# A change to a kernel

A Trainium2 kernel in raw Bass. Each change is traced through the code before it is run; then its result is given, and at the end why.

## The inputs

The reference program's inputs, by name, type and shape:

~~~text
L0_attn_x: float32 [4, 1024, 128]
L0_attn_Wq: float32 [128, 128]
L0_attn_bq: float32 [128]
L0_attn_Wk: float32 [128, 128]
L0_attn_bk: float32 [128]
L0_attn_Wv: float32 [128, 128]
L0_attn_bv: float32 [128]
L0_attn_Wo: float32 [128, 128]
L0_attn_bo: float32 [128]
L0_attn_J_attn: float32 [16, 8, 8]
L0_attn_lambda_attn: float32 []
L0_ffn_centroids: float32 [8, 128]
L0_ffn_gamma: float32 [8, 128]
L0_ffn_beta: float32 [8, 128]
L0_ffn_W1: float32 [8, 512, 128]
L0_ffn_b1: float32 [8, 512]
L0_ffn_W2: float32 [8, 128, 512]
L0_ffn_b2: float32 [8, 128]
L0_c: float32 [4, 128]
L0_wmod: float32 [128, 768]
~~~

## The kernel

This version passes the check below. Parts that the changes do not touch are left out, as marked.

~~~python
import concourse.bass as bass
from concourse import mybir
from contextlib import ExitStack
F32 = mybir.dt.float32
BF16 = mybir.dt.bfloat16
I32 = mybir.dt.int32
ALU = mybir.AluOpType
ACT = mybir.ActivationFunctionType
AX = mybir.AxisListType
B, S, D = 4, 1024, 128
H, HD = 16, 8
E, FF = 8, 512
P = 128
TB = S // P
NT = B * TB
HG = 4
NG = H // HG
GROUPS = B * NG
HALF = 512
EPS = 1e-5
BIG = 1e30
FC = FF // P
BODY_ROWS = (B - 1) * S
PHASES = ((0, (BODY_ROWS + E * (P - 1)) // P, BODY_ROWS + P, 0),
          ((BODY_ROWS + E * (P - 1)) // P, (S + E * (P - 1)) // P, S + P, 0))
SPLIT = PHASES[0][1]
SLOT_TILES = SPLIT + PHASES[1][1]
assert (SPLIT, SLOT_TILES) == (31, 46)
ROW = 2 * HD
TERMS = 6
KROWS = ROW * TERMS
MROWS = KROWS + 3
VW = HD + 1
ROWW = 3 * D + 1
TOKEN = 2 * D
GATE = 2 * D + 1
SHORT_ROW = 2 * D + 2
SLOT_ROWS = (E * PHASES[0][2], E * PHASES[1][2])
U = 8
def build(nc, x, Wq, bq, Wk, bk, Wv, bv, Wo, bo, J, lam, cent, gamma, beta, W1, b1, W2, b2, c, wmod, out):
    ctx = ExitStack()
    with ctx:
        def sb(name, shape, dt=F32):
            return ctx.enter_context(nc.sbuf_tensor(name, shape, dt))
        def sem(name):
            return ctx.enter_context(nc.semaphore(name))
        def dram(name, shape, dt=F32):
            return nc.dram_tensor(name, shape, dt, kind="Internal").ap()
# ... lines 49 to 55 left out
        X = sb("X", [P, NT, D])
# ... lines 57 to 67 left out
        JL = sb("JL", [P, P])
# ... lines 69 to 74 left out
        MB = sb("MB", [P, B, 4, D])
# ... lines 76 to 83 left out
        HT = sb("HT", [P, S])
        OT = sb("OT", [P, 2, HALF])
# ... lines 86 to 92 left out
        SQ = lambda r, h: stacks[:, r, 0, h, :]
        SK = lambda r, h: stacks[:, r, 1, h, :]
        PT = Aap[:, 16384:24576].rearrange("p (r h q) -> p r h q", r=4, h=HG)
# ... lines 96 to 100 left out
        FB = 8192
        xs_halves = [Aap[:, at:at + U * ROWW] for at in (8192, 16384)]
        XS = [half.rearrange("p (r d) -> p r d", r=U)[:, k, :] for half in xs_halves for k in range(U)]
        XSI = [half.bitcast(I32).rearrange("p (r d) -> p r d", r=U)[:, k, :] for half in xs_halves for k in range(U)]
        NX = len(XS)
        FB += U * ROWW
        XT = Aap[:, FB:FB + 384].rearrange("p (r d) -> p r d", r=3)
        FB += 384
        HR = Aap[:, 12288:13824].rearrange("p (r d) -> p r d", r=3)
        YS = Aap[:, 13824:14848].rearrange("p (r d) -> p r d", r=U)
# ... lines 111 to 113 left out
        VA = Bap[:, 11264:11264 + TB * H * VW].rearrange("p (g t h w) -> p g t h w", g=NG, t=TB, h=HG)
# ... lines 115 to 117 left out
        XN = T32[:, 3, :].rearrange("p (t d) -> p t d", d=D)
        NUM, DEN, AT, H2f = (T32[:, k, :] for k in range(4))
        H2 = H2f.rearrange("p (t d) -> p t d", d=D)
        PAY = Bap[:, 5120:5120 + TB * ROWW].rearrange("p (t w) -> p t w", w=ROWW)
        PAYI = Bap[:, 5120:5120 + TB * ROWW].bitcast(I32).rearrange("p (t w) -> p t w", w=ROWW)
        WOG = sb("WOG", [P, B, D])
        triu = sb("triu", [P, P], BF16)
        onesb = sb("onesb", [P, P], BF16)
        after = sb("after", [P, P], BF16)
# ... lines 127 to 130 left out
        DENP = sb("DENP", [P, P])
# ... lines 132 to 146 left out
        PS = ctx.enter_context(nc.psum_tensor("PS", [P, 8, HALF], F32))
        ps2 = lambda k: PS[:, k:k + 2, :].rearrange("p a b -> p (a b)")
        (w_in, rows_in, bias_in, j_in, consts_ok, pool_chain, dve_chain, post_chain, cols_ps, cols_ok,
# ... lines 150 to 152 left out
         pv_ok, ot_ok, res_ok, bn_ok, den_in, den_ok, rden_out, num_in, at_ok, h2_ok, h2t_ok, best_ok,
         alpha_t, alpha_ok, pay_ok, oh_ok, slots_ok, pool_step, sorted_out, sent, pads_ok, w1_in, w2_in, w_tr, w_ev, w_out, beta_in, b1_step, b1_ok, w_back,
         tiles_ok, xsT_ps, xt_ok, w1_ok, h_ps, hr_ok, y_ps, ys_step, ys_ok, sp_turn, pads_out, ones_ok, route_chain, row_max, bias_ok, rows_step, x_stats, h_stats, moments_step, x_moments, h_moments, x_normed, h_scaled, act_used, lnt_ok, rows_made, act_turn, last_sums, last_adds, last_norms, silu3_ok, mb_ok, r1_ok, mid_ok, parts0_q, parts0_k, b1_in, first_ones) = [sem(n) for n in (
            "w_in rows_in bias_in j_in consts_ok pool_chain dve_chain post_chain cols_ps cols_ok silu_e silu_ok "
# ... lines 157 to 159 left out
            "rden_out num_in at_ok h2_ok h2t_ok best_ok alpha_t alpha_ok pay_ok oh_ok slots_ok pool_step sorted_out sent "
            "pads_ok w1_in w2_in w_tr w_ev w_out beta_in b1_step b1_ok w_back tiles_ok xsT_ps xt_ok w1_ok h_ps hr_ok y_ps ys_step ys_ok sp_turn pads_out ones_ok route_chain row_max bias_ok rows_step x_stats h_stats moments_step x_moments h_moments x_normed h_scaled act_used lnt_ok rows_made act_turn last_sums last_adds last_norms silu3_ok mb_ok r1_ok mid_ok parts0_q parts0_k b1_in first_ones").split()]
        stack_in = [sem(f"stack_in{g}") for g in range(NG)]
        values_in = [sem(f"values_in{g}") for g in range(NG)]
# ... lines 164 to 168 left out
        UNITS = [(qc, kb) for qc in range(2) for kb in range(4 * qc + 4)]
        NU = len(UNITS)
        DIAG = [u for u, (qc, kb) in enumerate(UNITS) if kb >= 4 * qc]
        HALF_END = {max(u for u, (qc, _) in enumerate(UNITS) if qc == q): q for q in range(2)}
        LAG = 2
        W_PARTS = 4
        SB_, EB, MB_ = 3, 4, 2
        CHUNKS = [((0,), 4), ((0, 1, 2, 3), 0), ((1,), 4), ((0, 1), 2), ((2,), 4), ((0, 1), 3), ((3,), 4), ((2, 3), 2),
# ... lines 177 to 179 left out
        NM = len(CHUNKS)
        EARLY = 6
        STEPS = 33
# ... lines 183 to 185 left out
        SEQ = [("m", 1, k) for k in range(EARLY, NM)] + [("m", 2, 0), ("m", 2, 1), ("T", 1, 0)] + \
              [("m", 2, k) for k in range(2, EARLY)]
        PREP = ("X0", "X1", "Q0", "Q1", "K0", "K1", "V0", "V1", "J0", "J1")
        PREP_AT = tuple(10 + (37 * k) // 20 for k in range(len(PREP)))
        FIRST = [("P", 0, PREP.index(step)) for step in ("X0", "X1", "K0", "K1", "Q0", "Q1", "J0", "J1", "V0", "V1")] + [("m", 0, k) for k in range(NM)] + \
                [("m", 1, 0), ("m", 1, 1), ("T", 0, 0)] + [("m", 1, k) for k in range(2, EARLY)]
        SLOT_COST = [70 * (kb >= 4 * qc) + (HALF - max(0, kb - 4 * qc) * P) * 0.87 for qc, kb in UNITS for h in range(HG)]
        POST = ("O0", "O1", "H0", "H1", "S", "C")
        LEAD = -1400
        NEWTON = 3
        MOMENTS, POOL_MOMENTS = 5 + 3 * NEWTON, 6 + 4 * NEWTON
        POST_AT = {0: ((12, "D", "denominators"),),
# ... lines 198 to 201 left out
        NORMS_AT = dict(middle=dict(x=(2, 0), h=(3, 0)), last=dict(x=(1, 2), h=(2, 0)))
        POST_LAST = {0: ((10, "D", "denominators"), (24, "D", "attended"), (26, "R", "O0"), (27, "D", "stats_x0"), (28, "R", "O1"),
                         (29, "D", "stats_x1")),
                     1: tuple((at + 1, kind, k) for at, kind, k in POST_AT[2]), 2: POST_AT[3] + ((9, "D", "pads"),), 3: ((0, "D", "table"),)}
        STATS_AT = {2: ((13, "D", ("stats_b", 2)),), 3: ((13, "D", ("stats_b", 3)),)}
        D_COST = {("stats_b", b_): 1600 for b_ in (2, 3)} | dict(denominators=870, attended=1090, stats_x0=800, stats_x1=800, norm_x0=800, norm_x1=800, scale_h=1090,
                      shift_h=1090, stats_h0=800, stats_h1=800, norm_h0=800, norm_h1=800, weigh=80)
        R_COST = dict(O0=(580, 872), O1=(580, 872), H0=(250, 548), H1=(250, 548), S=(130, 640), C=(300, 500))
        P_COST = dict(X=(250, 548), Q=(250, 858), K=(250, 858), V=(770, 872), J=(250, 858))
        def item_cost(g, n, kind, k, prep):
            dve, pe_ = (D_COST.get(k, 110), 0) if kind == "D" else R_COST[k] if kind == "R" else P_COST[PREP[k][0]] if kind == "P" else \
                (1000, 213) if kind == "T" else (150 + chunk_cols(k) * 1.04 + (180 if CHUNKS[k][1] >= 4 else 0) + (250 if k == NM - 1 else 0),
                               chunk_cols(k) * 0.42 + (len(CHUNKS[k][0]) * 65 if CHUNKS[k][1] < 4 else 0))
            return dve, pe_
        BEST_IN = dict(middle=2, last=1)
        def schedule(prep, post, last):
            groups, n = [], 0
            for g in range(NG):
                seq = list(SEQ)
                extra = [(at, "P", k) for k, at in enumerate(PREP_AT)] if g == 0 and prep else []
                extra += post.get(g, ())
                for at, kind, k in reversed(sorted(extra, key=lambda it: it[0])):
                    seq.insert(min(len(seq), at * len(SEQ) // STEPS), (kind, 0, k))
                seq = [it for it in seq if not last or g + it[1] < NG]
                cost = [item_cost(g, m, kind, k, prep) for m, (kind, _, k) in enumerate(seq)]
                early = 0.82 if last and g == NG - 2 else 1.0
                pace = early * (sum(SLOT_COST) + sum(c[1] for c in cost)) / max(1, sum(c[0] for c in cost))
                slots, clock, m = [], 0, 0
                for i in range(NU * HG):
                    clock += SLOT_COST[i]
                    while m < len(seq) and (sum(c[0] for c in cost[:m]) * pace <= clock + LEAD or i == NU * HG - 1):
                        clock += cost[m][1]
                        slots.append(i)
# ... lines 235 to 241 left out
        BODIES = dict(first=schedule(True, STATS_AT, False), middle=schedule(True, POST_AT, False), last=schedule(False, POST_LAST, True))
        N0 = len(FIRST)
        PER = BODIES["middle"][1]
        N1 = N0 + BODIES["first"][1]
        N_END = N1 + (B - 2) * PER + BODIES["last"][1]
        BY_ACT = {body: [it[2] == "P" and PREP[it[5]][0] in "XQKJ" or it[2] == "R" and it[5] in ("H0", "H1")
                         for items in groups for it in items if it[2] != "D"] for body, (groups, _) in BODIES.items()}
        ACT_PER = {body: sum(by) for body, by in BY_ACT.items()}
        DVE_PER = {body: len(by) - sum(by) for body, by in BY_ACT.items()}
        N_END_DVE = N0 + DVE_PER["first"] + (B - 2) * DVE_PER["middle"] + DVE_PER["last"]
        def use(body, b, i):
            return N0 + i if body == "first" else N1 + (b - 1) * PER + i
        def dve_use(body, b, i):
            return (N0 if body == "first" else N0 + DVE_PER["first"] + (b - 1) * DVE_PER["middle"]) + i - sum(BY_ACT[body][:i])
        def act_use(body, b, i):
            return (0 if body == "first" else ACT_PER["first"] + (b - 1) * ACT_PER["middle"]) + sum(BY_ACT[body][:i])
        def banks(seq):
            at, had, out_ = 0, [None] * 4, []
            for i, (kind, k) in enumerate(seq):
                wide = 2 if kind == "m" and wide_chunk(k) or k == "C" else 1
                at += at % wide
                mine = [(at + w) % 4 for w in range(wide)]
                out_.append((mine[0], [had[m] for m in mine]))
                for m in mine:
                    had[m] = i
                at += wide
            return out_
        BANKS = {body: banks([(it[2], it[5]) for items in groups for it in items if it[2] != "D"])
                 for body, (groups, _) in BODIES.items()}
        FIRST_BANKS = banks([(kind, k) for kind, _, k in FIRST])
        TAIL_BANKS = ((0, None), (1, None), (0, 0), (1, 1), (0, 2), (0, 4))
        CLAMPED = "the table holds sums of flags and rows that a minimum keeps inside the regions"
        TILES = range(SLOT_TILES)
        GULPS = [(n, min(n + U, end)) for first, end in ((0, SPLIT), (SPLIT, SLOT_TILES)) for n in range(first, end, U)]
        gulp_at = {n: m for n, m in GULPS}
        TURNS, UPS = 3, 2
        R_AT = {6: ("O0", "O1"), 15: ("H0", "H1"), 17: ("S",), 19: ("C",)}
        ACT_AT = {18: "sigmoid"}
        POOL_AT = {15: 0, 16: 1, 17: 2, 18: 3, 19: 4, 22: 6}
        spread = lambda name, n0, at, per, n1=MOMENTS: tuple((at + (n - n0) // per, (name, n)) for n in range(n0, n1))
        TAIL = ((0, "denominators"), (5, "attended"), (6, "O0"), (6, "stats_x0"), (7, "O1"), (7, "stats_x1")) + \
# ... lines 283 to 287 left out
        TAIL_AT = {}
        for n_, step_ in TAIL:
            TAIL_AT.setdefault(n_, []).append(step_)
        def freed(body, b, i):
            before = BANKS[body][i][1]
            dve_was = [m for m in before if m is not None and not BY_ACT[body][m]]
            act_was = [m for m in before if m is not None and BY_ACT[body][m]]
            dve_value = dve_use(body, b, max(dve_was)) + 1 + MB_ if dve_was else dve_use(body, b, 0) + MB_ if None in before else None
            act_value = act_use(body, b, max(act_was)) + 1 if act_was else act_use(body, b, 0) if None in before and body != "first" else None
            return dve_value, act_value
        def first_freed(i):
            before = [m for m in FIRST_BANKS[i][1] if m is not None]
            return (max(before) + 1 + MB_ if before else None), None
        def unit_of(body, g, kind, k):
            return next(it[1] for it in BODIES[body][0][g] if it[2] == kind and it[5] == k) // HG + 1
        T_FIRST = FIRST.index(("T", 0, 0))
        assert (NU * HG) % SB_ == 0 and NU % EB == 0
        TENSORS = ((0, q_parts, 0), (2, k_parts, HD), (1, k_parts, 0), (3, q_parts, HD))
        PARTS_OUT = 12 * 16
        POS0_NUM, POS0_DEN = [next(n for n, it in enumerate(TENSORS) if it[0] == k) for k in (0, 1)]
        POS0 = {1: 0, 2: 1, 0: 2, 3: 3}
        AT_ROOT_X = 1
        AT_NORM_X = AT_ROOT_X + MOMENTS
        AT_SCALE = AT_NORM_X + 2
        AT_STATS_H, AT_ROOT_H = AT_SCALE + 1, AT_SCALE + 2
        AT_NORM_H = AT_ROOT_H + MOMENTS
        x_tile = lambda b: lambda t: X[:, bass.ds(b * TB + t, 1), :].rearrange("p a d -> p (a d)")
        h_tile = lambda t: H2[:, t, :]
        row_tile = lambda t: PAY[:, t, 0:D]
        @block.sync
        def _(sp):
            sp.dma_start(X[:, 0:TB, :], x[0].rearrange("(t p) d -> p t d", p=P)).then_inc(x_in[0], 16)
            for n, w in enumerate((Wq, Wk, Wv, Wo)):
                sp.dma_start(wraw[:, n, :], w).then_inc(w_in, 16)
            sp.dma_start(wm[:, :], wmod).then_inc(w_in, 16)
            sp.dma_start(Jr[:, :], J.rearrange("h r c -> (h r) c")).then_inc(j_in, 16)
            for b in range(1, B):
                sp.dma_start(X[:, b * TB:(b + 1) * TB, :], x[b].rearrange("(t p) d -> p t d", p=P)).then_inc(x_in[b], 16)
            def ones(r):
                sp.dma_start(stacks[KROWS:MROWS, r, 1, :, :], onesb[0:(MROWS - KROWS) * 32, :]).then_inc(first_ones if r < 2 else ones_ok, 16)
            sp.wait_ge(consts_ok, 1)
            ones(0)
            ones(1)
            sp.dma_start(W1r.rearrange("p (e c) d -> p e (c d)", e=E), W1.rearrange("e (p c) d -> p e (c d)", c=FC)).then_inc(w1_in, 16)
            sp.dma_start(Aap[:, 20480:24576].rearrange("p (e f) -> p e f", e=E), W2.rearrange("e d n -> d e n")).then_inc(w2_in, 16)
            Q_ROWS = ((0, 0, 3), (3, 0, 2), (5, 0, 1))
            K_ROWS = ((0, 0, 1), (1, 0, 1), (2, 0, 1), (3, 1, 1), (4, 1, 1), (5, 2, 1))
            def load_side(b, g, side):
                src, terms = ((q_parts, Q_ROWS), (k_parts, K_ROWS))[side]
                for t, j, n in terms:
                    sp.dma_start(stacks[t * ROW:(t + n) * ROW, g, side, :, :],
                                 src[bass.ds(b, 1), g * HG:(g + 1) * HG, j:j + n, :, :].rearrange("a h j r q -> (a j r) h q"))\
                        .then_inc(stack_in[g], 16)
            def load_group(b, g):
                load_side(b, g, 0)
                load_side(b, g, 1)
                load_values(g)
            def load_values(g):
                sp.dma_start(Vs[:, g, :], VA[:, g, :, :, :].rearrange("p t h w -> p (t h w)"))\
                    .then_inc(values_in[g], 16)
            def send_maxima(g, index):
                sp.wait_ge(max_used, index + 1 + MB_)
                sp.dma_start(stacks[KROWS:MROWS, g, 0, :, :].rearrange("r h (t q) -> r (h t) q", t=TB), mrow[HG * TB:P, :]).then_inc(m_in, 16)
            def store_half(b, g, half):
                sp.wait_ge(ot_ok, (b * NG + g) * 2 + half + 2)
                sp.dma_start(o_raw[bass.ds(b, 1), g, :, half * HALF:(half + 1) * HALF].rearrange("a p q -> (a p) q"),
                             OT[:, half, :]).then_inc(ot_out[half], 16)
            def store_parts(b, n):
                k, dst, off = TENSORS[n]
                sp.wait_ge(split_ok, b * 4 + n - 3)
                for j in range(3):
                    sp.dma_start(dst[bass.ds(b, 1), :, j, off:off + HD, :].rearrange("a h r q -> (a h) r q"),
                                 T16[:, k, j, :]).then_inc(parts_out, 16)
            def prepared(b):
                sp.wait_ge(parts_out, b * PARTS_OUT)
                sp.sem_inc(stored, 1)
                sp.wait_ge(va_ok, b + 1)
            for n in (1, 2):
                k, dst, off = TENSORS[n]
                sp.wait_ge(split0_ok, POS0[n] + 1)
                for j in range(3):
                    sp.dma_start(dst[0, :, j, off:off + HD, :], T16[:, k, j, :]).then_inc(parts0_k, 16)
            sp.wait_ge(parts0_k, PARTS_OUT // 2)
            load_side(0, 0, 1)
            sp.wait_ge(parts0_q, PARTS_OUT // 2)
            load_side(0, 0, 0)
            sp.wait_ge(va_ok, 1)
            load_values(0)
            load_group(0, 1)
            for k in range(2):
                sp.wait_ge(w_ev, 8 * k + 8)
                sp.dma_start(w_turned[:, k * E * FF:(k + 1) * E * FF], WTs[:, k * E * FF:(k + 1) * E * FF]).then_inc(w_out, 16)
            send_maxima(0, T_FIRST)
            sp.wait_ge(w_out, 32)
            for g in range(2, NG):
                ones(g)
                load_group(0, g)
            def by_head(b):
                return o_raw[bass.ds(b, 1), :, :, :].rearrange("a g (h r) q -> (a g h) r q", h=HG)
            def load_denominators(b):
                for half in range(2):
                    sp.wait_ge(ot_out[half], ((b + 1) * NG + 1) * 16)
                sp.dma_start(DENP[:, :], by_head(b)[:, HD, :].rearrange("k (t q) -> k t q", t=TB)).then_inc(den_in, 16)
            def store_reciprocals(b):
                sp.wait_ge(den_ok, b + 1)
                sp.dma_start(r_den[bass.ds(b, 1), :, :].rearrange("a h (t q) -> (a h t) q", t=TB), DENP[:, :]).then_inc(rden_out, 16)
            def load_numerators(b):
                if b >= B - 2:
                    sp.wait_ge(stored, B)
                    sp.wait_ge(sent, b + 1)
                else:
                    sp.wait_ge(split_ok, b * 4 + 4 + POS0_NUM + 1)
                sp.dma_start(NUM[:, :], by_head(b)[:, 0:HD, :]).then_inc(num_in, 16)
            def load_reciprocals(b):
                sp.wait_ge(rden_out, (b + 1) * 16)
                if b < B - 2:
                    sp.wait_ge(split_ok, b * 4 + 4 + POS0_DEN + 1)
                sp.dma_start(DEN[:, :], r_den[bass.ds(b, 1), :, :].rearrange("a h (o q) -> (a h) o q", o=1).to_broadcast([H, HD, S]))\
                    .then_inc(num_in, 16)
            def attention(b, body):
                for g in range(NG):
                    if body != "last" and g == 1:
                        if body == "middle":
                            load_reciprocals(b - 1)
                        for n in (1, 2, 3):
                            store_parts(b + 1, n)
                    store_half(b, g, 0)
                    if body != "first" and g == 0:
                        store_reciprocals(b - 1)
                    if body == "last" and g == 0:
                        load_numerators(b - 1)
                        load_reciprocals(b - 1)
                    if body != "last" or g + 1 < NG:
                        t_use = next(it[0] for it in BODIES[body][0][g] if it[2] == "T")
                        send_maxima((g + 1) % NG, dve_use(body, b, t_use))
                    if g == 1 and body != "last":
                        prepared(b + 1)
                    if body == "last" and g == 2:
                        begin(0)
                    if body == "middle" and g == 0:
                        load_numerators(b - 1)
                    if body != "last" and g == 0:
                        store_parts(b + 1, 0)
                    store_half(b, g, 1)
                    if body == "last" and g == 2:
                        sp.wait_ge(pv_ok, (b * NG + g + 1) * NU + EB)
                        for n in range(U):
                            load_tile(n)
                    if body != "last" and g == NG - 1:
                        load_denominators(b)
                    if body != "last" and g:
                        for place in (0, 1) if g == 1 else (g,):
                            sp.wait_ge(pv_ok, (b * NG + place + 1) * NU + EB)
                            load_group(b + 1, place)
                    if body == "last" and g < 2:
                        for k in range(W_PARTS):
                            sp.wait_ge(pv_ok, (b * NG + g + 1) * NU + EB + k)
                            part = slice(k * E * FF // W_PARTS, (k + 1) * E * FF // W_PARTS)
                            sp.dma_start((W1T, W2T)[g][:, part], w_turned[:, g * E * FF:(g + 1) * E * FF][:, part]).then_inc(w_back, 16)
            tile_rows = {}
            def read_rows(n):
                if n in gulp_at:
                    _, got = nc.values_load_multi_w_load_instructions(tile_row[0:1, n:gulp_at[n]], engines=[mybir.EngineType.SP], min_val=0,
                                                                      max_val=SLOT_ROWS[n >= SPLIT] - P, skip_runtime_bounds_check_because=CLAMPED)
                    for k, value in enumerate(got):
                        tile_rows[n + k] = value
            def begin(phase):
                first, tiles, region, offset = PHASES[phase]
                sp.wait_ge(pads_ok, phase + 1)
                for e in range(E):
                    pad = sp.value_load(pad_slot[0:1, e:e + 1], min_val=0, max_val=SLOT_ROWS[phase] - P)
                    wide = (ROWW, SHORT_ROW)[phase]
                    sp.dma_start((by_expert, last_by_expert)[phase][bass.ds(pad, P), :], pad_row[:, 0:wide]).then_inc(pads_out, 16)
                sp.wait_ge(tiles_ok, phase + 1)
                read_rows(first)
                sp.wait_ge(pads_out, (phase + 1) * E * 16)
                sp.wait_ge(sorted_out, (NT - TB, NT)[phase] * 16)
            def load_tile(n):
                if n not in tile_rows:
                    read_rows(n)
                wide = ROWW if n < SPLIT else SHORT_ROW
                sp.dma_start(XS[n % NX][:, 0:wide], (by_expert, last_by_expert)[n >= SPLIT][bass.ds(tile_rows[n], P), :]).then_inc(xs_in[n % NX], 16)
            attention(0, "first")
            for b in range(1, B - 1):
                attention(b, "middle")
            attention(B - 1, "last")
            sp.wait_ge(pv_ok, GROUPS * NU + EB)
            for n in (8, 9, 10):
                load_tile(n)
            load_denominators(B - 1)
            sp.wait_ge(stored, B)
            sp.wait_ge(sent, B)
            load_numerators(B - 1)
            for n in (11, 12, 13):
                load_tile(n)
            store_reciprocals(B - 1)
            for n in (14, 15):
                load_tile(n)
            load_reciprocals(B - 1)
            for n in range(NX, SLOT_TILES):
                if n == SPLIT:
                    begin(1)
                sp.wait_ge(y_out[n % U], (n - NX) // U * 16 + 16)
                load_tile(n)
        @block.gpsimd
        def _(pool):
            g = nc.gpsimd
            g.memset(ident[:, :], 0.0)
            g.memset(zero[:, :], 0.0)
            g.memset(mask[:, :], 0.0)
            g.memset(triu[:, :], 1.0)
            g.memset(onesb[:, :], 1.0)
            g.memset(after[:, :], 0.0)
            g.memset(of_head[:, :], 1.0)
            g.iota(iotai[:, 0:48], [[1, 48]], base=0, channel_multiplier=0)
            g.iota(iotai[:, 48:48 + NT + 1], [[P, NT + 1]], base=0, channel_multiplier=0)
            g.iota(iotai[:, 81:82], [[0, 1]], base=0, channel_multiplier=1)
            g.iota(token[:, :], [[P, NT]], base=0, channel_multiplier=1)
            g.memset(pad_row[:, 0:TOKEN], 0.0)
            g.memset(pad_row[:, GATE:ROWW], 0.0)
            g.iota(pad_row[:, TOKEN:GATE].bitcast(I32), [[0, 1]], base=B * S, channel_multiplier=1).then_inc(pool_chain, 1)
            pool.wait_ge(pool_chain, 1)
            g.affine_select(out=ident[:, :], in_=ident[:, :], compare_op=ALU.not_equal, fill=1.0, base=0,
                            pattern=[[-1, P]], channel_multiplier=1)
            g.affine_select(out=of_head[:, :], in_=of_head[:, :], compare_op=ALU.is_ge, fill=0.0, base=0,
                            pattern=[[-HD, H]], channel_multiplier=1)
            g.affine_select(out=mask[:, S - P:S], in_=mask[:, S - P:S], compare_op=ALU.is_ge, fill=-BIG, base=0,
                            pattern=[[-1, P]], channel_multiplier=1)
            g.affine_select(out=after[:, :], in_=after[:, :], compare_op=ALU.is_ge, fill=-BIG, base=0,
                            pattern=[[1, P]], channel_multiplier=-1)
# ... lines 518 to 527 left out
            def split(b, n, done_sem):
                k = TENSORS[n][0]
                pool.wait_ge(first_ok, b * 4 + n + 1)
                a = T32[:, k, :]
                g.tensor_tensor(a, a, T16[:, k, 0, :], ALU.subtract).then_inc(split_step, 1)
                done = b * 8 - 8 + 2 * n
                pool.wait_ge(split_step, done + 1)
                g.tensor_tensor(T16[:, k, 1, :], a, zero[:, 0:1].to_broadcast([P, S]), ALU.add).then_inc(split_step, 1)
                pool.wait_ge(split_step, done + 2)
                g.tensor_tensor(T16[:, k, 2, :], a, T16[:, k, 1, :], ALU.subtract).then_inc(done_sem, 1)
# ... lines 538 to 560 left out
            def residual(b):
                pool.wait_ge(xn_ok, b + 1)
                xb = X[:, bass.ds(b * TB, TB), :]
                g.tensor_tensor(xb, xb, ga_bo[:, bass.ds(b, 1), :].to_broadcast([P, TB, D]), ALU.add).then_inc(res_ok, 1)
            def split_batch(b):
                residual(b)
                for n in range(len(TENSORS)):
                    split(b, n, split_ok)
# ... lines 569 to 594 left out
            def later_rows():
                at = slice(2 * TB, NT)
                pool.wait_ge(bn_ok, B)
                for n in range(POOL_MOMENTS):
                    pool_moment(n, lambda k: lnt[:, k, at], stat[:, at, :], 1).then_inc(rows_step, 1)
                    pool.wait_ge(rows_step, n + 1)
                pool.sem_inc(lnt_ok, 1)
            def moments(b, which, stats_ok, moments_ok):
                pool.wait_ge(stats_ok, b + 1)
                for n in range(POOL_MOMENTS):
                    ins = pool_moment(n, lambda k: ln2[:, k, :], stat2, 8)
                    if n == POOL_MOMENTS - 1:
                        ins.then_inc(moments_ok, 1)
                        return
                    ins.then_inc(moments_step, 1)
                    pool.wait_ge(moments_step, (b * 2 + which) * (POOL_MOMENTS - 1) + n + 1)
            def scale_shift(b):
                over = lambda k: MB[:, bass.ds(b, 1), k, :].to_broadcast([P, TB, D])
                pool.wait_ge(x_normed, b + 1)
                g.tensor_tensor(H2, H2, over(2), ALU.mult).then_inc(h_scaled, 1)
                pool.wait_ge(h_scaled, b + 1)
                g.tensor_tensor(H2, H2, over(1), ALU.add).then_inc(h2_ok, 1)
            def row_sums(b):
                over = lambda k: MB[:, bass.ds(b, 1), k, :].to_broadcast([P, TB, D])
                pool.wait_ge(stored, min(b + 3, B))
                pool.wait_ge(h2_ok, b + 1)
                g.tensor_tensor(PAY[:, :, D:2 * D], H2, over(3), ALU.mult).then_inc(pool_step, 1)
                moments(b, 1, h_stats, h_moments)
                pool.wait_ge(pool_step, b * 4 + 1)
                g.tensor_tensor(PAY[:, :, D:2 * D], PAY[:, :, D:2 * D], X[:, bass.ds(b * TB, TB), :], ALU.add).then_inc(pool_step, 1)
                g.tensor_tensor(PAYI[:, :, TOKEN], token[:, bass.ds(b * TB, TB)], iotai[:, 0:1].to_broadcast([P, TB]), ALU.add)\
                    .then_inc(pool_step, 1)
            def row_factors(b):
                over = lambda k: MB[:, bass.ds(b, 1), k, :].to_broadcast([P, TB, D])
                pool.wait_ge(alpha_ok, b + 1)
                g.tensor_tensor(PAY[:, :, GATE:ROWW], rs[:, 2, :].unsqueeze(2).to_broadcast([P, TB, D]), over(3), ALU.mult)\
                    .then_inc(pool_step, 1)
            def scatter_rows(b, group):
                pool.wait_ge(pool_step, b * 4 + 4)
                pool.wait_ge(slots_ok, b + 1)
                pool.wait_ge(pay_ok, b + 1)
                pool.sem_inc(rows_made, 1)
                for t in range(TB):
                    pool.wait_ge(pv_ok, group * NU + EB + 2 + t)
                    g.indirect_dma_start(by_expert, bass.IndirectOffsetOnAxis(ap=slot[:, t:t + 1], axis=0), PAY[:, t, :], None)\
                        .then_inc(sorted_out, 16)
            def send_rows(b, group):
                moments(b, 0, x_stats, x_moments)
                scale_shift(b)
                row_sums(b)
                row_factors(b)
                scatter_rows(b, group)
                pool.wait_ge(sorted_out, (b + 1) * TB * 16)
                pool.sem_inc(sent, 1)
# ... lines 649 to 695 left out
        def _(act):
# ... lines 697 to 715 left out
            def tanh_q(b):
                act.wait_ge(q32_ok, b + 1)
                if b > 0:
                    act.wait_ge(stored, b)
                a.activation(T32[:, 4, :], T32[:, 0, :], ACT.Tanh, scale=HD ** 0.5).then_inc(tanh_ok, 1)
            def first_q(b):
                if b > 1:
                    act.wait_ge(sent, b - 1)
                a.activation(T16[:, 0, 0, :], T32[:, 0, :], ACT.Copy).then_inc(first_ok, 1)
            def tanh_k(b):
                act.wait_ge(k32_ok, b + 1)
                a.activation(T32[:, 2, :], T32[:, 1, :], ACT.Tanh)
            def first_tanh_k(b):
                a.activation(T16[:, 2, 0, :], T32[:, 1, :], ACT.Tanh).then_inc(first_ok, 1)
            def first_k(b):
                a.activation(T16[:, 1, 0, :], T32[:, 1, :], ACT.Copy).then_inc(first_ok, 1)
            def first_j(b):
                act.wait_ge(j32_ok, b + 1)
                a.activation(T16[:, 3, 0, :], T32[:, 3, :], ACT.Copy).then_inc(first_ok, 1)
            def sigmoid(b):
                act.wait_ge(best_ok, b + 1)
                a.activation(rs[:, 1, :], rs[:, 0, :], ACT.Tanh, scale=0.5).then_inc(alpha_t, 1)
            def norm_rows(b, t):
                if t == 0:
                    act.wait_ge(stored, b)
                    act.wait_ge(lnt_ok, min(b, 2))
                    if b > 1:
                        act.wait_ge(rows_made, b - 1)
                row = lambda k: lnt[:, k, bass.ds(b * TB + t, 1)]
                last = a.activation(XN[:, t, :], X[:, bass.ds(b * TB + t, 1), :].rearrange("p a d -> p (a d)"), ACT.Identity, bias=row(1), scale=row(7))
                if t == TB - 1:
                    last.then_inc(xn_ok, 1)
            def evacuated(b, kind, step, bank, index, done):
# ... lines 749 to 763 left out
                if half:
                    act.wait_ge(act_used, done)
                    act.sem_inc(dict(X=ht_ok, Q=q32_ok, K=k32_ok, J=j32_ok, H=h2t_ok)[what], 1)
            def post_norm(b, dst, src, first, moments_ok):
                act.wait_ge(moments_ok, b + 1)
                for t in range(first, first + 4):
                    last = a.activation(dst(t), src(t), ACT.Identity, bias=ln2[:, 8, t:t + 1], scale=ln2[:, 7, t:t + 1])
                return last
            def norm_x0(b):
                post_norm(b, h_tile, x_tile(b), 0, x_moments)
            def norm_x1(b):
                post_norm(b, h_tile, x_tile(b), 4, x_moments).then_inc(x_normed, 1)
            def norm_h0(b):
                post_norm(b, row_tile, h_tile, 0, h_moments)
            def norm_h1(b):
                post_norm(b, row_tile, h_tile, 4, h_moments).then_inc(pay_ok, 1)
            def act_steps(body):
                steps = {}
                if body != "last":
                    for t in range(TB):
                        steps.setdefault((0, t // 2), []).append((1 + 2 * (t % 2), lambda b, t=t: norm_rows(b, t), 1))
                    for k, which in ((3, (tanh_q, first_q)), (5, (tanh_k, first_tanh_k, first_k)), (9, (first_j,))):
                        for n, step in enumerate(which):
                            assert unit_of(body, 0, "P", k) + (n + 1) // 2 < NU
                            steps.setdefault((0, unit_of(body, 0, "P", k) + (n + 1) // 2), []).append((1 if n % 2 else 3, step, 1))
                if body != "first":
                    g = BEST_IN[body]
                    steps.setdefault((g, min(NU - 1, unit_of(body, g, "D", ("best", 0)))), []).append((3, sigmoid, -1))
# ... lines 792 to 796 left out
            def middle0(n):
                k = TENSORS[n][0]
                act.wait_ge(r1_ok, POS0[n] + 1)
                a.activation(T16[:, k, 1, :], T32[:, k, :], ACT.Copy).then_inc(mid_ok, 1)
# ... lines 801 to 819 left out
            def evacuate(b, g, half):
                act.wait_ge(pv_ok, (b * NG + g) * NU + max(u for u in HALF_END if HALF_END[u] == half) + 1 + EB)
                act.wait_ge(ot_out[half], (b * NG + g + 1) * 16)
                a.activation(OT[:, half, :], PS[:, 7, :], ACT.Copy).then_inc(ot_ok, 1)
            def attention(b, body):
                steps = act_steps(body)
                for g in range(NG):
                    uses = [it for it in BODIES[body][0][g] if it[2] != "D"]
                    mine = {}
                    for m, it in enumerate(uses):
                        if BY_ACT[body][it[0]]:
                            shared = m + 1 < len(uses) and uses[m + 1][1] == it[1]
                            mine.setdefault(it[1] if shared else min(NU * HG - 1, it[1] + 1), []).append(it)
                    for u, (qc, kb) in enumerate(UNITS):
# ... lines 834 to 846 left out
                        if u == LAG + 3:
                            evacuate(b, g, 0)
                        if u == LAG - 1 and g:
                            evacuate(b, g - 1, 1)
                if body == "last":
                    begin_tiles()
                evacuate(b, NG - 1, 1)
            def begin_tiles():
                act.wait_ge(tiles_ok, 1)
                act.wait_ge(w_back, 2 * W_PARTS * 16)
                read_experts(0)
                weights(0)
            expert = {}
            def read_experts(n):
                if n == SPLIT:
                    act.wait_ge(tiles_ok, 2)
                if n in gulp_at:
                    _, got = nc.values_load_multi_w_load_instructions(tile_e[0:1, n:gulp_at[n]], engines=[mybir.EngineType.Activation], min_val=0,
                                                                      max_val=E - 1, skip_runtime_bounds_check_because=CLAMPED)
                    for k, value in enumerate(got):
                        expert[n + k] = value
            def weights(n):
                if n >= 3:
                    act.wait_ge(h_ps, n - 2)
                a.activation(W1C[n % 3], W1T[:, bass.ds(expert[n] * FF, FF)], ACT.Copy).then_inc(w1_ok, 1)
            attention(0, "first")
            for b in range(1, B - 1):
                attention(b, "middle")
            attention(B - 1, "last")
            def hidden(n):
                act.wait_ge(h_ps, n + 1)
                if n >= 3:
                    act.wait_ge(y_ps, n - 2)
                for k in range(FC):
                    last = a.activation(HR[:, n % 3, k * P:(k + 1) * P], PS[:, 3 + n % 2, k * P:(k + 1) * P], ACT.Relu,
                                        bias=b1p[:, bass.ds(expert[n] * FC + k, 1)])
                last.then_inc(hr_ok, 1)
# ... lines 884 to 894 left out
        def _(pe):
# ... lines 896 to 911 left out
            def modulations():
                pe.wait_ge(silu_ok, 1)
                for b in range(B):
                    last = mm(PS[:, 4 + b, :], silu_b[:, b, :], wm[:, 2 * D:6 * D], start=True, stop=True)
                last.then_inc(mod_ps, 1)
            def project(b, step, bank):
# ... lines 918 to 933 left out
                else:
                    start = b == 0
                    if start and step == "K0":
                        pe.wait_ge(modT_ok, 1)
                    if step == ("K0" if start else "Q0"):
# ... lines 939 to 1002 left out
            def turn_weights(k):
                if k % 8 == 0:
                    pe.wait_ge((w1_in, w2_in)[k // 8], 16)
                if k == 0:
                    pe.wait_ge(mb_ok, 1)
                if k >= 4:
                    pe.wait_ge(w_ev, k - 3)
                for j in range(4):
                    last = t_.transpose(PS[:, 4 + k % 4, j * P:(j + 1) * P], W1r[:, k * 4 + j, :] if k < 8 else W2r[:, k - 8, j, :], ident[:, :])
                last.then_inc(w_tr, 1)
            turned_weights = 0
            for i, (kind, ahead, k) in enumerate(FIRST):
                maximum(kind, ahead, k, first_freed(i), FIRST_BANKS[i][0], 0, ahead)
                if i == len(PREP) - 1:
                    modulations()
                for _ in range(6 if i == len(PREP) - 1 else 1 if i >= len(PREP) and turned_weights < 16 else 0):
                    turn_weights(turned_weights)
                    turned_weights += 1
# ... lines 1021 to 1036 left out
            def attention(b, body):
                trail = []
                for g in range(NG):
                    gi = b * NG + g
                    todo = BODIES[body][0][g]
                    for u, (qc, kb) in enumerate(UNITS):
                        if u == 0:
                            pe.wait_ge(m_in, (gi + 1) * 16)
                            if body == "first" and g == 2:
                                pe.wait_ge(ones_ok, 2 * 16)
                        off = max(0, kb - 4 * qc) * P
                        for h in range(HG):
# ... lines 1049 to 1056 left out
                            last.then_inc(s_ps, 1)
                            for i, _, kind, place, ahead, k in [it for it in todo if it[1] == n and it[2] != "D"]:
                                maximum(kind, place, k, freed(body, b, i), BANKS[body][i][0],
                                        b + {"P": 1, "R": -1}.get(kind, (g + ahead) // NG), gi + ahead)
# ... lines 1061 to 1063 left out
                for g, u in trail:
                    products(b, g, u)
            attention(0, "first")
            for b in range(1, B - 1):
                attention(b, "middle")
            attention(B - 1, "last")
            def tail(k):
                bank, before = TAIL_BANKS[k]
                maximum("R", 0, POST[k], (N_END_DVE + MB_ + (0 if before is None else before + 1), None), bank, B - 1, 0)
# ... lines 1073 to 1075 left out
            def read_experts(n):
                if n == SPLIT:
                    pe.wait_ge(tiles_ok, 2)
                if n in gulp_at:
                    _, got = nc.values_load_multi_w_load_instructions(tile_e[0:1, n:gulp_at[n]], engines=[mybir.EngineType.PE], min_val=0,
                                                                      max_val=E - 1, skip_runtime_bounds_check_because=CLAMPED)
                    for k, value in enumerate(got):
                        expert[n + k] = value
            def turn(n):
                pe.wait_ge(xs_in[n % NX], (n // NX + 1) * 16)
                if n >= 2:
                    pe.wait_ge(xt_ok, n - 1)
                t_.transpose(PS[:, (2, 5)[n % 2], 0:P], XS[n % NX][:, 0:D], ident[:, :]).then_inc(xsT_ps, 1)
            def up(n):
                pe.wait_ge(xt_ok, n + 1)
                pe.wait_ge(w1_ok, n + 1)
                if n >= 2:
                    pe.wait_ge(hr_ok, n - 1)
                for k in range(FC):
                    last = mm(PS[:, 3 + n % 2, k * P:(k + 1) * P], W1C[n % 3][:, k * P:(k + 1) * P], XT[:, n % 3, :],
                              start=(k == 0), stop=True, skip_group_check=True)
                last.then_inc(h_ps, 1)
            def down(n):
                read_experts(n)
                pe.wait_ge(hr_ok, n + 1)
                if n >= 2:
                    pe.wait_ge(ys_step, 2 * n - 3)
                for k in range(FC):
                    last = mm(PS[:, 6 + n % 2, 0:D], HR[:, n % 3, k * P:(k + 1) * P],
                              W2T[:, bass.ds(expert[n] * FF + k * P, P)], start=(k == 0), stop=(k == FC - 1))
                last.then_inc(y_ps, 1)
# ... lines 1107 to 1124 left out
        def _(dve):
            v = nc.vector
            count = [0]
            def link(ins):
                count[0] += 1
                ins.then_inc(dve_chain, 1)
                dve.wait_ge(dve_chain, count[0])
            def tt(o, a, b_, op):
                return v.tensor_tensor(o, a, b_, op)
# ... lines 1134 to 1152 left out
            def normed(o, src, n):
                return v.tensor_scalar(o, src[:, bass.ds(n, 1), :].rearrange("p a d -> p (a d)"), lnt[:, 0, bass.ds(n, 1)],
                                       lnt[:, 7, bass.ds(n, 1)], ALU.subtract, ALU.mult)
            dve.sem_inc(max_used, MB_)
            v.memset(block_max[:, :, :, :, :], -3e38)
            def batch_stats(b):
                dve.wait_ge(x_in[b], 16)
                for t in range(TB):
                    last = v.bn_stats(stat[:, b * TB + t, :], X[:, b * TB + t, :])
                last.then_inc(bn_ok, 1)
            def batch_root(b0, b1, n):
                if n == 0:
                    dve.wait_ge(bn_ok, b1)
                link(moment_step(n, lambda k: lnt[:, k, b0 * TB:b1 * TB], stat[:, b0 * TB:b1 * TB, :]))
                if b0 and n == MOMENTS - 1:
                    at = slice(b0 * TB, b1 * TB)
                    v.scalar_tensor_tensor(lnt[:, 1, at], lnt[:, 0, at], -1.0, lnt[:, 7, at], ALU.mult, ALU.mult).then_inc(lnt_ok, 1)
# ... lines 1170 to 1197 left out
            def norm_row(b, t):
                last = normed(XN[:, t, :], X, b * TB + t)
                if t == TB - 1:
                    last.then_inc(xn_ok, 1)
            def projected(b, step, bank):
# ... lines 1203 to 1215 left out
                else:
                    if later and half == 0:
                        for g in range(NG):
                            dve.wait_ge(values_in[g], b * 16)
# ... lines 1220 to 1225 left out
            def linked(n):
                dve.wait_ge(post_chain, n)
            def after_routing(b, n):
                dve.wait_ge(route_chain, b * ROUTE_LINKS + n)
            L2 = lambda k: ln2[:, k, :]
            over = lambda b, k: MB[:, bass.ds(b, 1), k, :].to_broadcast([P, TB, D])
            RANK, PLACE, ROUTE_LINKS = 4, 5, 7
            def half_stats(b, src, half, done):
                for t in range(half * 4, half * 4 + 4):
                    last = v.bn_stats(stat2[:, t, :], src(t))
                if half:
                    last.then_inc(post_chain if b == B - 1 else done, 1)
            def half_norm(b, dst, src, half):
                for t in range(half * 4, half * 4 + 4):
                    last = v.tensor_scalar(dst(t), src(t), ln2[:, 0, t:t + 1], ln2[:, 7, t:t + 1], ALU.subtract, ALU.mult)
                return last
# ... lines 1242 to 1316 left out
            def place_rows(b, n):
                if n == 0:
                    after_routing(b, RANK + 1)
                    tt(rank, rank, onehot, ALU.mult).then_inc(route_chain, 1)
                    return
                after_routing(b, PLACE + n)
                if n == 1:
                    v.tensor_reduce(rs[:, 3, :], rank, AX.X, ALU.add).then_inc(route_chain, 1)
                else:
                    v.tensor_copy(slot[:, :], rs[:, 3, :]).then_inc(slots_ok, 1)
            def tile_table(phase):
                first, tiles, region_rows, offset = PHASES[phase]
                tw_, tv_, tu_ = tw, tv[:, 0:tiles, :], tu[:, 0:tiles, :]
                iota_ = iota_t[:, 0:tiles]
# ... lines 1331 to 1350 left out
                yield
                v.tensor_copy(tile_e[:, first:first + tiles], ones_)
                link(v.tensor_reduce(rows_, tu_, AX.X, ALU.add))
                link(v.scalar_tensor_tensor(rows_, iota_, float(P), rows_, ALU.mult, ALU.add))
                link(v.tensor_scalar(rows_, rows_, region[:, 0:1], None, ALU.add))
                link(v.tensor_scalar(rows_, rows_, base[:, E - 1:E], None, ALU.min))
                v.tensor_copy(tile_row[:, first:first + tiles], rows_).then_inc(tiles_ok, 1)
                dve.wait_ge(tiles_ok, phase + 1)
                if phase == 0:
# ... lines 1360 to 1437 left out
            def rest0(n):
                k = TENSORS[n][0]
                dve.wait_ge(first_ok, POS0[n] + 1)
                tt(T32[:, k, :], T32[:, k, :], T16[:, k, 0, :], ALU.subtract).then_inc(r1_ok, 1)
            def middle0(n):
                k = TENSORS[n][0]
                dve.wait_ge(r1_ok, POS0[n] + 1)
                v.tensor_copy(T16[:, k, 1, :], T32[:, k, :]).then_inc(split0_step, 1)
            def last0(n):
                k = TENSORS[n][0]
                dve.wait_ge(r1_ok, POS0[n] + 1)
                if n == 1:
                    dve.wait_ge(split0_step, 1)
                else:
                    dve.wait_ge(mid_ok, POS0[n])
                tt(T16[:, k, 2, :], T32[:, k, :], T16[:, k, 1, :], ALU.subtract).then_inc(split0_ok, 1)
            def first_item(i):
                kind, ahead, k = FIRST[i]
                maximum(kind, ahead, k, i, FIRST_BANKS[i][0], ahead, i + 1 + MB_)
# ... lines 1457 to 1480 left out
            def attention(b, body):
                for g in range(NG):
                    for i, _, kind, place, ahead, k in BODIES[body][0][g]:
                        if kind == "D":
                            only_dve(b - 1, k)
                        elif not BY_ACT[body][i]:
                            maximum(kind, place, k, use(body, b, i), BANKS[body][i][0],
                                    b + 1 if kind == "P" else b - 1 if kind == "R" else b * NG + g + ahead, dve_use(body, b, i) + 1 + MB_)
            attention(0, "first")
            for b in range(1, B - 1):
                attention(b, "middle")
            attention(B - 1, "last")
            expert = {}
            def read_experts(n):
                if n == SPLIT:
                    dve.wait_ge(tiles_ok, 2)
                if n in gulp_at:
                    _, got = nc.values_load_multi_w_load_instructions(tile_e[0:1, n:gulp_at[n]], engines=[mybir.EngineType.DVE], min_val=0,
                                                                      max_val=E - 1, skip_runtime_bounds_check_because=CLAMPED)
                    for k, value in enumerate(got):
                        expert[n + k] = value
# ... lines 1502 to 1515 left out
            def turned(n):
                dve.wait_ge(xsT_ps, n + 1)
                if n >= 3:
                    dve.wait_ge(h_ps, n - 2)
                v.tensor_copy(XT[:, n % 3, :], PS[:, (2, 5)[n % 2], 0:P]).then_inc(xt_ok, 1)
# ... lines 1521 to 1533 left out
_INS = ['L0_attn_x', 'L0_attn_Wq', 'L0_attn_bq', 'L0_attn_Wk', 'L0_attn_bk', 'L0_attn_Wv', 'L0_attn_bv', 'L0_attn_Wo',
        'L0_attn_bo', 'L0_attn_J_attn', 'L0_attn_lambda_attn', 'L0_ffn_centroids', 'L0_ffn_gamma', 'L0_ffn_beta',
        'L0_ffn_W1', 'L0_ffn_b1', 'L0_ffn_W2', 'L0_ffn_b2', 'L0_c', 'L0_wmod']
_OUTS = [((B, S, D), 'float32')]
def kernel(**inputs):
# ... lines 1539 to 1544 left out
    for name in _INS:
# ... lines 1546 to 1549 left out
        args.append(nc.dram_tensor(f"in_{name}_dram", a.shape, _mybir.dt.from_np(a.dtype), kind="ExternalInput").ap())
    for i, (shape, dtype) in enumerate(_OUTS):
        dt = _mybir.dt.from_np(_np.dtype(dtype))
        args.append(nc.dram_tensor(f"out_{i}_dram", shape, dt, kind="ExternalOutput").ap())
# ... lines 1554 to 1558 left out
~~~

## The check

Each version is built for the chip and then run in the instruction-level simulator with its race detector on. The run must end, and the outputs must be finite and agree with the reference within bounds. A version can fail by a data race, a semaphore race, a deadlock, NaN or inf, wrong values, a read of memory that it has not written, or a refusal by the build. The simulator fills memory that was never written with NaN and refuses most reads of bytes that still belong to an earlier tile.

## Change 1, to the kernel above

~~~diff
--- before.py
+++ after.py
@@ -378,8 +378,8 @@
                 sp.wait_ge(w_ev, 8 * k + 8)
                 sp.dma_start(w_turned[:, k * E * FF:(k + 1) * E * FF], WTs[:, k * E * FF:(k + 1) * E * FF]).then_inc(w_out, 16)
             send_maxima(0, T_FIRST)
-            sp.wait_ge(w_out, 32)
-            for g in range(2, NG):
+            def late_group(g):
+                sp.wait_ge(w_out, 32)
                 ones(g)
                 load_group(0, g)
             def by_head(b):
@@ -412,6 +412,8 @@
                         for n in (1, 2, 3):
                             store_parts(b + 1, n)
                     store_half(b, g, 0)
+                    if body == "first" and g == 0:
+                        late_group(2)
                     if body != "first" and g == 0:
                         store_reciprocals(b - 1)
                     if body == "last" and g == 0:
@@ -429,6 +431,8 @@
                     if body != "last" and g == 0:
                         store_parts(b + 1, 0)
                     store_half(b, g, 1)
+                    if body == "first" and g == 0:
+                        late_group(3)
                     if body == "last" and g == 2:
                         sp.wait_ge(pv_ok, (b * NG + g + 1) * NU + EB)
                         for n in range(U):
~~~

### Trace

1. The diff, hunk by hunk.
 - Hunk 1: the SP loop `for g in range(2, NG)`, with its `sp.wait_ge(w_out, 32)`, becomes a function `late_group(g)`. It holds `ones(g)` (ones_ok, stacks rows KROWS:MROWS) and `load_group(0, g)` (stack_in[g], values_in[g], stacks, Vs, VA).
 - Hunk 2: in `attention`, body "first", g == 0, `late_group(2)` follows `store_half(b, g, 0)`.
 - Hunk 3: same body and g, `late_group(3)` follows `store_half(b, g, 1)`.

2. New SP order for b=0, g=0: store_half(0,0,0), late_group(2), send_maxima(1, …), store_parts(1,0), store_half(0,0,1), late_group(3). `attention(0, "first")` runs once, so groups 2 and 3 are each loaded once. `late_group` is defined before it is called, and `ones` and `load_group` are earlier names. Operands are unchanged.

3. w_out: does dropping the early wait expose anything? The wait of 32 now stands inside each call, so each late load still follows the turned-weight stores. The store_half, placed earlier in the queue, touches only OT and o_raw. This closes on `sp.wait_ge(w_out, 32)`.

4. ones_ok: PE waits `ones_ok, 2 * 16` at g == 2. The two calls give 16 each, 32 in total, and one wait on the full total cannot pass early. As a count this holds, provided late_group(3) is reached.

5. Group 2: does late_group(2) arrive in time? store_half(0,0,0) needs ot_ok ≥ 2. ACT runs `evacuate(b, g, 0)` at u == LAG+3 = 5 and waits pv_ok ≥ 0+3+1+EB = 8. SEQ for g=0 starts with ("m",1,k), which reads group 1, already loaded in the prologue. The first group 2 items, ("m",2,0) and ("m",2,1), stand at SEQ indices NM-6 and NM-5, near the end of the 48 score slots. The half ends at unit 3, with LAG 2, so the load can be issued in between. The exact slot comes from `schedule`, partly left out; nothing printed puts it before unit 5.

6. Group 3: who needs its load, and when? Its maxima are ("m",2,k) in g=1. Its values have another reader of the semaphore. In DVE's `projected` the printed lines are `if later and half == 0:`, `for g in range(NG):`, `dve.wait_ge(values_in[g], b * 16)`. This protects VA: load_values copies `VA[:, g, …]` to Vs, and the next batch's V projection overwrites VA. The branch head is left out, but the semaphore and the V-sized guard name the step.

7. When does that wait run? BODIES["first"] is schedule(True, …), so the P items sit in g == 0. The DVE loop calls maximum with `b + 1 if kind == "P"`, so b = 1 and the wait is values_in[g] ≥ 16 for g = 0, 1, 2 and 3. V is not in "XQKJ", so BY_ACT is false and DVE does V0. PREP index 6 gives PREP_AT = 10 + (37*6)//20 = 21, inserted at 21*len(SEQ)//33.

8. Where is T of the same group? SEQ has length (NM-6)+2+1+4 = NM+1, with T at index NM-4, five from the end. With length 33, V0 goes at 21 and T stands at 28. V0 precedes T for any length above 13; the full CHUNKS list is left out, and STEPS = 33 fits a length near 33.

9. Can values_in[3] reach 16 while DVE stands at V0? Its only supply for batch 0 is late_group(3), behind send_maxima(1) and store_half(0,0,1) on SP.
 - send_maxima(1, dve_use of the g=0 T item) waits `max_used`, which DVE raises only on reaching T, after V0.
 - SP therefore stops there, and late_group(3) is never issued.
 - DVE stays at V0 with values_in[3] = 0.

10. Is there a second way round? Even past send_maxima, store_half(0,0,1) needs ot_ok ≥ 3. ACT does that evacuation at `u == LAG - 1 and g`, in group 1. PE starts group 1 only at `pe.wait_ge(m_in, 32)`, which needs the same send_maxima(1). The cycle has no other entrance: DVE V0 → values_in[3] → SP → max_used → DVE.

11. Would the old order have met it? The removed loop issued load_group(0,3) before `attention`, with values waiting only on va_ok 1 and w_out, so V0 found 16. The wait in step 6 was supplied by the block that moved.

12. Weighing: group 2 and the ones close. The group 3 values wait makes a cycle between SP and DVE on any timing, since both queues take their instructions in order. The unseen head of the `projected` branch is the main doubt. The forecast is a hang in the first batch's group 0.

Verdict before the run: it deadlocks (chance of passing: 4 in 100).

### Result

The version deadlocked.

~~~text
DeadlockException: Deadlock detected!
simulate(): machine quiescent with 58 timeline(s) still parked — deadlock:
  core 0 I-1138: parked on SemWait { wait: SyncWait { sync_type: semaphore, id: 123, ant_name: Some("first_ok"), wait_mode: sem_ge_imm, wait_value: Some(6), wait_reg: None }, receive_overhead_ns: 35 }
  core 0 I-119: parked on SemWait { wait: SyncWait { sync_type: semaphore, id: 133, ant_name: Some("max_used"), wait_mode: sem_ge_imm, wait_value: Some(62), wait_reg: None }, receive_overhead_ns: 0 }
  core 0 I-13215: parked on SemWait { wait: SyncWait { sync_type: semaphore, id: 214, ant_name: Some("values_in3"), wait_mode: sem_ge_imm, wait_value: Some(16), wait_reg: None }, receive_overhead_ns: 7 }
[cut]
~~~

## Trying a fix

Step 9 found it: `values_in3` at 16 is DVE's wait in V0, and `max_used` at 62 is SP's in `send_maxima(1, …)`, ahead of `late_group(3)`. The message is cut. Group 3 must load before that send; directly after `late_group(2)` keeps both loads deferred.

~~~diff
--- before.py
+++ after.py
@@ -415,4 +415,5 @@
                     if body == "first" and g == 0:
                         late_group(2)
+                        late_group(3)
                     if body != "first" and g == 0:
                         store_reciprocals(b - 1)
@@ -432,6 +433,4 @@
                         store_parts(b + 1, 0)
                     store_half(b, g, 1)
-                    if body == "first" and g == 0:
-                        late_group(3)
                     if body == "last" and g == 2:
                         sp.wait_ge(pv_ok, (b * NG + g + 1) * NU + EB)
~~~

DVE tests `values_in` in group order and parked on the fourth, so group 2's load had already landed from the same place in SP's queue. Group 3's load now follows it with no new unmet wait, so V0 can finish, T can raise `max_used`, and `send_maxima` can pass. Counts stay unchanged, `ones_ok` still reaching 32. The remaining risk is an ordering in left-out lines that relied on the early loads; it looks small. Chance of passing: 90 in 100.

The patched version passed the check.

The run confirms that loading group 3 before `send_maxima(1, …)` breaks the cycle; it was not run on a chip. This cures the fault but gives up the change's later place for group 3, whose stack rows this wait does not name: "Group 3 must load before that send" is too wide, as DVE's wait needs `load_values(3)` alone. The message names no engine, and naming DVE's V0 rested on the left-out head of `projected`.

## Why change 1 failed

A wait must not stand in a queue before the only supplier of something that its own supplier needs first. The old queue kept to this: SP issued every batch 0 `load_values` before `attention`, so DVE's wait for 16 on `values_in` did not depend on SP's sends inside group 0.

A chip would hang too. The cycle is in the program's semaphores, and the Trainium skill's page on debugging hangs lists an unsatisfiable set of semaphore waits as a cause.

The trace in hindsight. The forecast before the first run was right, by the right cause. Step 9 decided it, on the index counts of steps 7 and 8.

Step 11 is false where it says "with values waiting only on va_ok 1 and w_out": in the old queue they also stood behind `send_maxima(0, T_FIRST)`, which waits `max_used` for `T_FIRST + 1 + MB_`, and behind the other prologue waits. The finding is untouched.

Step 8 is false where it says that `STEPS = 33` fits a `SEQ` length near 33. The parked 62 is index 59 plus 1 plus `MB_`, and T's index on DVE in group 0 is (NM + 17) + (NM - 4) + 2, with V0 and V1 before it; so NM is 22 and the length is 23. The finding is untouched, since step 8 needs only a length above 13.

Step 6 is incomplete where it gives group 3's maxima as `("m",2,k)` in g=1: those with `k` from `EARLY` on are `("m",1,k)` in g=2. The finding is untouched.

Steps 6 to 8 rested on the unseen head of the `projected` branch. The first run settles that the wait for 16 exists and is never met. Step 5 left the slot of group 2's maxima open; the patched version keeps `late_group(2)` in its place and passes, which settles it in the simulator.

To carry over. When a load is moved later in one engine's queue, list every wait on its semaphore, including those that only guard the source against overwriting. Check that no wait now standing before the load needs, directly or through other queues, an increment that comes after a wait for this load.
